# A change to a kernel

A Trainium2 kernel in raw Bass. Each change is traced through the code before it is run; then its result is given, and at the end why.

## The inputs

From the reference program:

~~~python
kernel_name = 'mk_seq_preln_d1_jaxref_r8_aaf74a'
_drawn_inputs = setup_inputs
def setup_inputs(seed: int=0):
    np.random.seed(seed)
    _w = jnp.asarray
    def _L0_attn_setup():
        import jax, jax.numpy as jnp
        import numpy as np
        import math
        N_HEADS, D_HEAD, D_MODEL = (16, 64, 128)
        B, S = (4, 256)
        NEG_MASK = -100000.0
        key = jax.random.key(seed)
        ks = jax.random.split(key, 9)
        bound = math.sqrt(6.0 / (D_MODEL + D_HEAD))
        def w(k):
            return jax.random.uniform(k, (N_HEADS, D_MODEL, D_HEAD), jnp.float32, -bound, bound)
        return {'x': jax.random.normal(ks[0], (B, S, D_MODEL), jnp.float32), 'Q_w': w(ks[1]), 'Q_b': jnp.zeros((N_HEADS, D_HEAD), jnp.float32), 'K_w': w(ks[2]), 'K_b': jnp.zeros((N_HEADS, D_HEAD), jnp.float32), 'V_w': w(ks[3]), 'V_b': jnp.zeros((N_HEADS, D_HEAD), jnp.float32), 'O_w': jax.random.uniform(ks[4], (N_HEADS, D_HEAD, D_MODEL), jnp.float32, -bound, bound), 'O_b': jnp.zeros((D_MODEL,), jnp.float32)}
    _L0_attn_in = _L0_attn_setup()
    def _L0_ffn_setup():
        import jax, jax.numpy as jnp
        import numpy as np
        E = 8
        H = 128
        D = 128
        TOP_K = 2
        key = jax.random.key(seed)
        k0, k1, k2, k3 = jax.random.split(key, 4)
        x = jax.random.normal(k0, (1, 256, H), dtype=jnp.float32)
        router_w = jax.random.normal(k1, (E, H), dtype=jnp.float32) * (1.0 / np.sqrt(H))
        up_proj = jax.random.normal(k2, (E, H, 2 * D), dtype=jnp.float32) * (1.0 / np.sqrt(H))
        down_proj = jax.random.normal(k3, (E, D, H), dtype=jnp.float32) * (1.0 / np.sqrt(D))
        return {'x': x, 'router_w': router_w, 'up_proj': up_proj, 'down_proj': down_proj}
    _L0_ffn_in = _L0_ffn_setup()
    _d = {'L0_attn_x': _L0_attn_in['x'], 'L0_attn_Q_w': _L0_attn_in['Q_w'], 'L0_attn_Q_b': _L0_attn_in['Q_b'], 'L0_attn_K_w': _L0_attn_in['K_w'], 'L0_attn_K_b': _L0_attn_in['K_b'], 'L0_attn_V_w': _L0_attn_in['V_w'], 'L0_attn_V_b': _L0_attn_in['V_b'], 'L0_attn_O_w': _L0_attn_in['O_w'], 'L0_attn_O_b': _L0_attn_in['O_b'], 'L0_ffn_router_w': _L0_ffn_in['router_w'], 'L0_ffn_up_proj': _L0_ffn_in['up_proj'], 'L0_ffn_down_proj': _L0_ffn_in['down_proj']}
    _x0 = _d['L0_attn_x']
    _d['L0_attn_x'] = jax.random.normal(jax.random.fold_in(jax.random.key(seed), 1), (4, 512, 128), dtype=_x0.dtype)
    del _x0
    return _d
def setup_inputs(seed=0):
    import zlib
    import numpy as np
    out = dict(_drawn_inputs(seed))
    spreads = {'L0_attn_Q_b': (0.0, 0.1),
     'L0_attn_K_b': (0.0, 0.1),
     'L0_attn_V_b': (0.0, 0.1),
     'L0_attn_O_b': (0.0, 0.1)}
    factors = {}
    for name, (base, spread) in spreads.items():
        noise = np.random.default_rng([zlib.crc32(name.encode()), seed]).standard_normal(out[name].shape)
        drawn = base * np.exp(spread * noise) if base else spread * noise
        out[name] = jnp.asarray(drawn.astype(out[name].dtype))
    for name, factor in factors.items():
        out[name] = (out[name] * factor).astype(out[name].dtype)
    return out
~~~

## The kernel

This version passes the check below. Parts that the changes do not touch are left out, as marked.

~~~python
from contextlib import ExitStack
import concourse.bass as bass
from concourse import mybir
F32 = mybir.dt.float32
F16 = mybir.dt.float16
BF16 = mybir.dt.bfloat16
ALU = mybir.AluOpType
ACT = mybir.ActivationFunctionType
AX_X = mybir.AxisListType.X
P = 128
WS = 16.0
EPS = 1e-5
NEG = -1e30
def build(nc, x, Q_w, Q_b, K_w, K_b, V_w, V_b, O_w, O_b, router_w, up_proj, down_proj, out):
    B, S, D = x.shape
    H, _, DH = Q_w.shape
    E, _, D2 = up_proj.shape
    assert D == P and 2 * DH == P and S == 4 * P and D2 == 2 * P and B == 4
    QT = S // P
    TILES = B * QT
    PAIRS = H // 2
    STEPS = PAIRS * B
    SC = WS * WS * DH ** 0.5
    VW = DH + 1
    VAL, MAX, ROW, EXP, ATT, STORE = 2, 2, 3, 4, 5, 6
    x_t = x.rearrange("b (t p) d -> p (b t) d", p=P)
    out_t = out.rearrange("b (t p) d -> p (b t) d", p=P)
    with ExitStack() as ctx:
        def sem(name):
            return ctx.enter_context(nc.semaphore(name))
        ARENA = 53000
        arena = ctx.enter_context(nc.sbuf_tensor("arena", [P, ARENA], F32))
        at = [0]
# ... lines 34 to 38 left out
        def f32(a, *shape):
            n = 1
            for k in shape:
                n *= k
            v = arena[:, a:a + n]
            return v if len(shape) == 1 else v.rearrange(*names(shape), **sizes(shape))
# ... lines 45 to 55 left out
        identf = f32(cut(P), P)
        mask = f16(cut(S // 2), S, dt=BF16)
        cols = f32(cut(32), 4, PAIRS)
        routh = f16(cut(E // 2), E)
        routl = f16(cut(E // 2), E)
        stats = f32(cut(TILES * 6), TILES, 6)
        mv = f32(cut(TILES * 2), TILES, 2)
        rstd = f32(cut(TILES), TILES)
        xTh = f16(cut(TILES * P // 2), TILES * P)
        xTl = f16(cut(TILES * P // 2), TILES * P)
        wqh, wql, wkh, wkl, wvh, wvl = (f16(cut(H * DH // 2), PAIRS, P) for _ in range(6))
# ... lines 67 to 70 left out
        ATh = f16(at_at, PAIRS, B, S)
        ATl = f16(at_at + PAIRS * TILES * P // 2, PAIRS, B, S)
        stack_at = cut(4 * 2 * 4 * S // 2)
        KLO, KHI, QHL, QSH = range(4)
        stack = f16(stack_at, 4, 4, 2, S)
        src_at = cut(2 * 4 * S // 2)
# ... lines 77 to 87 left out
        bias = f32(cut(4), 3)
        An = f32(cut(S), QT, P)
        xraw = f32(at_at, TILES, P)
        wraw = [f32(at_at + TILES * P + i * H * DH, PAIRS, P) for i in range(3)]
        xn = f32(at_at + TILES * P + 3 * H * DH, TILES, P)
        small = f32(at_at + 2 * TILES * P + 3 * H * DH, P)
        raw2 = f32(later_at, 4 * 1024)
        oraw = raw2[:, 0:PAIRS * P]
        upraw = raw2[:, 1024:1024 + E * D2]
        dnraw = raw2[:, 3072:3072 + E * P]
        w2_at = later_at + 4096
# ... lines 99 to 109 stand in the diff
        hl = f16(ph_at + 4 * S // 2, 4, S)
# ... lines 111 to 117 stand in the diff
        st_b = bank[2:4]
        sn_b = bank[4:6]
        o_b = bank[6:8]
        x_in = [sem(f"x_in{b}") for b in range(B)]
        w_in = [sem(f"w_in{i}") for i in range(3)]
        small_in = sem("small_in")
        ident_done, const_done = sem("ident_done"), sem("const_done")
        stat_done, ln_done = sem("stat_done"), sem("ln_done")
        sd_done, rs_done = sem("sd_done"), sem("rs_done")
        xt_mm, xh_done, xl_done = sem("xt_mm"), sem("xh_done"), sem("xl_done")
        cols_mm, cols_done = sem("cols_mm"), sem("cols_done")
        wh_done, wl_done = sem("wh_done"), sem("wl_done")
# ... lines 130 to 132 left out
        dup_done = [sem("dup_done0"), sem("dup_done1")]
        shift_in = [sem("shift_in0"), sem("shift_in1")]
        sn_mm, max_done, mt_mm, mrow_done = sem("sn_mm"), sem("max_done"), sem("mt_mm"), sem("mrow_done")
        st_mm, exp_done, tri_done = sem("st_mm"), sem("exp_done"), sem("tri_done")
        pha_done, phd_done, pl_done = sem("pha_done"), sem("phd_done"), sem("pl_done")
        av_mm, rec_done, norm_done = sem("av_mm"), sem("rec_done"), sem("norm_done")
        at_mm, ath_done, atl_done = sem("at_mm"), sem("ath_done"), sem("atl_done")
# ... lines 140 to 145 stand in the diff
        rout_mm, chain, gexp_in, gexp_done, gate_done = (
            sem("rout_mm"), sem("chain"), sem("gexp_in"), sem("gexp_done"), sem("gate_done"))
        up_mm, sil_done, h_done, hh_done, hl_done = (
            sem("up_mm"), sem("sil_done"), sem("h_done"), sem("hh_done"), sem("hl_done"))
        dn_mm, acc_done, out_done = sem("dn_mm"), sem("acc_done"), sem("out_done")
# ... lines 151 to 156 left out
        def wait(eng, s, value):
            if not isinstance(value, int) or value > 0:
                eng.wait_ge(s, value)
        def live(n):
            k, c = n
            return not isinstance(k, int) or 0 <= B * k + c < STEPS
        def minus(n, d):
            return (n[0], n[1] - d)
        def where(n):
            k, c = n
            return k + c // B, c % B
        def pipeline(eng, step, between=None):
            for c in range(STORE):
                if between:
                    between(c)
                step((0, c))
            with eng.Fori(1, PAIRS - 1) as k:
# ... lines 174 to 182 stand in the diff
                    step((e, c))
            for c in range(lag):
                step((E, c))
# ... lines 186 to 188 left out
        PH_ACT = [0, 1, 2, 4]
        def ph_wait(eng, n, u):
            if u in PH_ACT:
                eng.wait_ge(pha_done, count(n, len(PH_ACT), PH_ACT.index(u) + 1))
            else:
                rest = [w for w in range(5) if w not in PH_ACT]
# ... lines 195 to 203 left out
        def _(sp):
            def load_x(b):
                sp.dma_start(xraw[:, QT * b:QT * b + QT, :], x_t[:, QT * b:QT * b + QT, :]).then_inc(x_in[b], 16)
            def load_w(i):
                sp.dma_start(wraw[i].rearrange("p a (h d) -> p (a h) d", h=2),
# ... lines 209 to 220 stand in the diff
            def step(s):
                m = minus(s, ROW)
                if live(m):
                    sp.wait_ge(mrow_done, count(m, 1, 1))
                    sp.dma_start(stack[DH:DH + 1, m[1] % 4, QSH, :, :].rearrange("p h (t q) -> p (h t) q", t=QT),
                                 mrow[0:8, m[1] % 2, :]).then_inc(shift_in[m[1] % 2], 16)
                if live(s):
                    r, p = s[1] % 4, s[1] % 2
                    if isinstance(s[0], int):
                        sp.wait_ge(lo_done, count(s, 2, 2))
                    wait(sp, st_mm, count(s, 5, -15))
                    for h in range(2):
                        own = slice(DH * h, DH * h + DH)
# ... lines 234 to 248 stand in the diff
            sp.wait_ge(out_done, 16 * B)
        @block.gpsimd
        def _(pool):
# ... lines 252 to 254 left out
            g.memset(identf, 0.0).then_inc(ident_done, 1)
# ... lines 256 to 266 left out
            for kind in (KLO, QSH):
                g.memset(arena[DH:P, stack_at:stack_at + 8 * 2 * S].rearrange("p (r k n) -> p r k n", r=4, k=4)[:, :, kind, :],
                         0.0).then_inc(ident_done, 1)
            pool.wait_ge(ident_done, 8)
            for h in range(2):
                g.memset(stack[DH:DH + 1, :, KLO, h, :], SC).then_inc(ident_done, 1)
# ... lines 273 to 278 stand in the diff
                    pool.wait_ge(exp_done, count(m, 5, w + 1))
                if live(n):
                    if u == 0:
                        wait(pool, av_mm, count(n, 2, -2))
                    ph_wait(pool, n, u)
                    g.tensor_tensor(Pl[:, n[1] % 2, u, :], P32[:, (5 * n[1] + u) % 4, :], Ph[:, n[1] % 2, u, :],
                                    ALU.subtract).then_inc(pl_done, 1)
                if live(m):
# ... lines 287 to 293 left out
                    g.affine_select(out=v, in_=v, compare_op=ALU.is_ge, fill=0.0, base=0, pattern=pattern,
                                    channel_multiplier=-1).then_inc(tri_done, 1)
            def step(s):
                m, n = minus(s, EXP), minus(s, EXP + 1)
                low_then_tri((n, 3), (m, 0))
                low_then_tri((n, 4), (m, 1))
# ... lines 300 to 308 stand in the diff
                    wait(pool, dn_mm, count(n, 1, -3))
                    g.tensor_tensor(hl[:, n[1] % 4, :], h32[:, n[1] % 2, :], hh[:, n[1] % 4, :],
                                    ALU.subtract).then_inc(hl_done, 1)
            for c in range(B):
                moe((0, c))
            with pool.Fori(1, E) as e:
                for c in range(B):
                    moe((e, c))
        @block.scalar
        def _(act):
            a = nc.scalar
# ... lines 320 to 353 stand in the diff
                wait(act, pl_done, count(m, 5, u - 3))
                a.activation(P32[:, idx % 4, :], st_b[idx % 2][:, :], ACT.Exp, scale=1.0 / SC).then_inc(exp_done, 1)
            def high(m, u):
                idx = 5 * m[1] + u
                if u == PH_ACT[0]:
                    wait(act, av_mm, count(m, 2, -2))
                act.wait_ge(tri_done, count(m, 5, u + 1))
                a.activation(Ph[:, m[1] % 2, u, :], P32[:, idx % 4, :], ACT.Identity).then_inc(pha_done, 1)
            def step(s):
# ... lines 363 to 393 left out
                if live(t):
                    a.activation(ATh[:, k, b, :], proj_b[1][:, :], ACT.Identity,
                                 bias=bias[:, 2:3]).then_inc(ath_done, 1)
# ... lines 397 to 401 left out
            def halves_high(s, i):
                r = s[1] % 2
                if s[1] % B == 0 and i == 0:
                    act.wait_ge(qkbias_done, where(s)[0] + 1)
                act.wait_ge(proj_mm, count(s, 2, i + 1))
                if i == 0:
                    wait(act, dup_done[r], halfcount(s, 96, 0))
                a.activation(halves[:, r, (2, 1)[i], :], proj_b[i][:, :], ACT.Identity,
# ... lines 410 to 425 stand in the diff
                a.activation(sil[:, n[1] % 2, :], bank[n[1] % 2][:, :], ACT.Silu, scale=1.0 / WS).then_inc(sil_done, 1)
            def hhigh(n):
                act.wait_ge(h_done, count(n, 1, 1))
                wait(act, dn_mm, count(n, 1, -3))
                a.activation(hh[:, n[1] % 4, :], h32[:, n[1] % 2, :], ACT.Identity).then_inc(hh_done, 1)
            def moe(n):
                if live(n):
                    silu(n)
# ... lines 434 to 440 stand in the diff
            links = [0]
            def link(ins):
# ... lines 443 to 492 stand in the diff
                    wait(dve, mt_mm, count(m, 1, -1))
                dve.wait_ge(sn_mm, count(m, 5, g + 1))
                idx = 5 * m[1] + g
                wait(dve, max_done, count(m, 8, ([0] + SN_CUM)[g]))
                v.memset(dummy[:, 3:4], 0.0)
                for h, i, first in SN[g]:
# ... lines 499 to 507 left out
            def halves_low(s, i):
                hi, lo = ((2, 3), (1, 0))[i]
# ... lines 510 to 515 left out
            def step(s):
# ... lines 517 to 561 left out
                if live(t):
                    dve.wait_ge(ath_done, count(t, 1, 1))
                    v.scalar_tensor_tensor(ATl[:, k0(t), t[1] % B, :], proj_b[1][:, :], bias[:, 2:3],
                                           ATh[:, k0(t), t[1] % B, :], ALU.add, ALU.subtract).then_inc(atl_done, 1)
                if live(w):
                    maxima(w, 4)
            def k0(n):
# ... lines 569 to 630 stand in the diff
                    wait(dve, hl_done, count(n, 1, -1))
                    dve.wait_ge(sil_done, count(n, 1, 1))
                    v.tensor_tensor(h32[:, n[1] % 2, :], bank[2 + n[1] % 2][:, :], sil[:, n[1] % 2, :],
                                    ALU.mult).then_inc(h_done, 1)
                m = minus(n, 2)
                if live(m):
                    e, b = where(m)
                    dve.wait_ge(dn_mm, count(m, 1, 1))
# ... lines 639 to 648 stand in the diff
                pe.matmul(dst, ah, bh, start=first, stop=False)
                pe.matmul(dst, ah, bl, start=False, stop=False)
                return pe.matmul(dst, al, bh, start=False, stop=last)
            def x_transposed(b):
                pe.wait_ge(ln_done, QT * (b + 1))
                for t in range(QT):
                    mm = pe.transpose(bank[XT_BANK[b]][:, P * t:P * t + P], xn[:, QT * b + t, :], identf)
                mm.then_inc(xt_mm, 1)
            pe.wait_ge(ident_done, 3)
# ... lines 658 to 669 stand in the diff
                    wait(pe, vl_done, count(s, 1, -VAL))
                else:
                    wait(pe, atl_done, count(s, 1, -STORE))
                if i == 0:
                    wait(pe, lo_done, count(s, 2, -1))
                else:
                    wait(pe, lo_done, count(s, 2, 0))
                if isinstance(s[0], int) and s[0] == 0:
                    pe.wait_ge(xl_done, b + 1)
                    pe.wait_ge(wl_done, i + 1)
                rows = slice(S * b, S * b + S)
                wh, wl = ((wqh, wql), (wkh, wkl))[i]
                three(proj_b[i][:, :], wh[:, k, :], wl[:, k, :], xTh[:, rows], xTl[:, rows]).then_inc(proj_mm, 1)
            def values(v):
                k, b = where(v)
                s = (v[0], v[1] + VAL)
# ... lines 686 to 692 stand in the diff
                mm.then_inc(v_mm, 1)
            def scores_t(m, u):
# ... lines 695 to 697 left out
                wait(pe, exp_done, count(m, 5, u - 1))
                for h, j, first in ST[u]:
                    keys, rows = slice(P * j, P * j + P), slice(P * j, S)
                    dst = st_b[idx % 2][:, first:first + S - P * j]
                    st = stack[:, r, :, h]
                    pe.matmul(dst, st[:, KHI, keys], st[:, QHL, rows], start=True, stop=False)
                    mm = pe.matmul(dst, st[:, KLO, keys], st[:, QSH, rows], start=False, stop=True)
                mm.then_inc(st_mm, 1)
            def scores_n(m, g):
                idx, r = 5 * m[1] + g, m[1] % 4
                if g == 0:
                    pe.wait_ge(dup_done[m[1] % 2], halfcount(m, 96, 96))
                if g == 1:
                    wait(pe, mrow_done, count(m, 1, 0))
                wait(pe, max_done, count(m, 8, ([-2, 0] + SN_CUM)[g]))
                for h, i, first in SN[g]:
                    st = stack[:, r, :, h]
                    mm = pe.matmul(sn_b[idx % 2][:, first:first + P * (i + 1)], st[:, QHL, P * i:P * i + P],
                                   st[:, KHI, 0:P * (i + 1)], start=True, stop=True)
                mm.then_inc(sn_mm, 1)
            def attend(m, h):
# ... lines 719 to 721 left out
                for i in range(QT):
                    dst = o_b[h][:, VW * i:VW * i + VW]
                    for j in range(i + 1):
                        vh, vl = Vh[:, m[1] % 4, j, h, :], Vl[:, m[1] % 4, j, h, :]
                        ph, pl = p_block(Ph, m, h, j, i), p_block(Pl, m, h, j, i)
                        pe.matmul(dst, ph, vh, start=(j == 0), stop=False)
                        pe.matmul(dst[:, 0:DH], ph, vl, start=False, stop=False)
                        mm = pe.matmul(dst, pl, vh, start=False, stop=(j == i))
# ... lines 730 to 742 stand in the diff
                    scores_n(w, 1)
                if live(s):
# ... lines 745 to 750 stand in the diff
                    scores_n(w, 2)
                if live(m):
                    scores_t(m, 2)
                if live(t):
                    pe.wait_ge(norm_done, count(t, 2, 2))
                    wait(pe, lo_done, count(s, 2, 2) if live(s) else 2 * STEPS)
                    wait(pe, atl_done, count(t, 1, 0))
# ... lines 758 to 763 stand in the diff
                    scores_t(m, 3)
                if live(a):
                    attend(a, 0)
                if live(w):
# ... lines 768 to 803 stand in the diff
                    three(bank[2 * i + n[1] % 2][:, :], uph[:, e, cs], upl[:, e, cs],
                          xTh[:, rows], xTl[:, rows]).then_inc(up_mm, 1)
            def down(m):
                e, b = where(m)
                pe.wait_ge(hl_done, count(m, 1, 1))
# ... lines 809 to 815 stand in the diff
                if live(n):
                    up(n)
                m = minus(n, 2)
# ... lines 819 to 826 stand in the diff
def kernel(**inputs):
    import numpy as _np
# ... lines 829 to 844 left out
~~~

## The check

Each version is built for the chip and then run in the instruction-level simulator with its race detector on. The run must end, and the outputs must be finite and agree with the reference within bounds. A version can fail by a data race, a semaphore race, a deadlock, NaN or inf, wrong values, a read of memory that it has not written, or a refusal by the build. The simulator fills memory that was never written with NaN and refuses most reads of bytes that still belong to an earlier tile.

## Change 1, to the kernel above

~~~diff
--- before.py
+++ after.py
@@ -99,11 +99,10 @@
         oh, ol = (f16(w2_at + i * 512, PAIRS, P) for i in range(2))
         uph, upl = (f16(w2_at + 1024 + i * 1024, E, D2) for i in range(2))
         dnh, dnl = (f16(w2_at + 3072 + i * 512, E, P) for i in range(2))
-        x1 = f32(stack_at + 4096 + P, TILES, P)
+        x1 = f32(stack_at + 2048 + P, TILES, P)
         xn2 = f32(src_at, TILES, P)
         xres = f32(stack_at, TILES, P)
         obb = f32(stack_at + 2048, P)
-        xob = f32(stack_at + 2048 + P, TILES, P)
         sil = f32(p32_at, 2, S)
         h32 = f32(p32_at + 2 * S, 2, S)
         hh = f16(ph_at, 4, S)
@@ -111,7 +110,10 @@
         gl_at = ph_at + 4 * S
         G = [f32(gl_at + i * TILES * E, TILES, E) for i in range(8)]
         g1 = [f32(gl_at + 8 * TILES * E + i * TILES, TILES) for i in range(4)]
-        assert gl_at + 8 * TILES * E + 4 * TILES < at[0] and stack_at + 3 * TILES * P + P <= src_at
+        assert gl_at + 8 * TILES * E + 4 * TILES < at[0] and stack_at + 2 * TILES * P + P <= src_at
+        OUT_BANK = [0, 4, 0, 4]
+        ROUT_BANK = [5, 4]
+        X2_BANK = [2, 3, 6, 7]
         XT_BANK = [6, 7, 2, 3]
         bank = [ctx.enter_context(nc.psum_tensor(f"bank{i}", [P, 512], F32)) for i in range(8)]
         proj_b = bank[0:2]
@@ -140,6 +142,7 @@
         x2_in, w2_in = sem("x2_in"), [sem(f"w2_in{i}") for i in range(3)]
         w2h_done, w2l_done = sem("w2h_done"), sem("w2l_done")
         xob_done = sem("xob_done")
+        wvs_done, wvl_done = sem("wvs_done"), sem("wvl_done")
         o_mm, x1_done = sem("o_mm"), sem("x1_done")
         stat2_done, sd2_done, rs2_done, ln2_done = sem("stat2_done"), sem("sd2_done"), sem("rs2_done"), sem("ln2_done")
         x2t_mm, x2h_done, x2l_done = sem("x2t_mm"), sem("x2h_done"), sem("x2l_done")
@@ -174,9 +177,13 @@
                 for c in range(STORE - B, STORE):
                     step((k, c))
             for c in range(STORE - B, STORE + B):
+                if between:
+                    between(B * (PAIRS - 1) + c)
                 step((PAIRS - 1, c))
-        def pipeline_moe(eng, step, lag):
+        def pipeline_moe(eng, step, lag, between=None):
             for c in range(B):
+                if between:
+                    between(c)
                 step((0, c))
             with eng.Fori(1, E) as e:
                 for c in range(B):
@@ -209,12 +216,12 @@
                              (Q_w, K_w, V_w)[i].rearrange("h m d -> m h d")).then_inc(w_in[i], 16)
             load_x(0)
             load_w(0)
+            load_w(1)
+            load_x(1)
             sp.dma_start(small[0:8, :], Q_b.rearrange("(a h) d -> a (h d)", h=2)).then_inc(small_in, 16)
             sp.dma_start(small[8:16, :], K_b.rearrange("(a h) d -> a (h d)", h=2)).then_inc(small_in, 16)
             sp.dma_start(small[16:24, :], V_b.rearrange("(a h) d -> a (h d)", h=2)).then_inc(small_in, 16)
             sp.dma_start(small[24:32, :], router_w).then_inc(small_in, 16)
-            load_x(1)
-            load_w(1)
             load_x(2)
             load_x(3)
             load_w(2)
@@ -234,15 +241,25 @@
                         sp.dma_start(stack[0:DH, r, 0:3, h, :], halves[own, p, 0:3, :]).then_inc(dup_done[p], 16)
                         sp.dma_start(stack[0:DH, r, QSH, h, :], halves[own, p, 2, :]).then_inc(dup_done[p], 16)
                         sp.dma_start(stack[DH:P, r, 1:3, h, :], halves[own, p, 1:4:2, :]).then_inc(dup_done[p], 16)
+            def prepare(c):
+                if c == 2:
+                    sp.dma_start(oraw.rearrange("p (a m) -> p a m", a=PAIRS),
+                                 O_w.rearrange("(a h) d m -> (h d) a m", h=2)).then_inc(w2_in[0], 16)
+                if c in (4, 5):
+                    half = slice(E // 2 * (c - 4), E // 2 * (c - 3))
+                    sp.dma_start(upraw.rearrange("p (e n) -> p e n", e=E)[:, half, :],
+                                 up_proj[half].rearrange("e h n -> h e n")).then_inc(w2_in[1], 16)
+                if c == STEPS:
+                    sp.dma_start(dnraw.rearrange("p (e n) -> p e n", e=E),
+                                 down_proj.rearrange("e h n -> h e n")).then_inc(w2_in[2], 16)
+                if c == STEPS + 1:
+                    sp.wait_ge(st_mm, 5 * (STEPS - 3))
+                    sp.dma_start(xres[:, :, :], x_t).then_inc(x2_in, 16)
+                if c == STEPS + 2:
+                    sp.wait_ge(st_mm, 5 * (STEPS - 2))
+                    sp.dma_start(obb[:, :], O_b.rearrange("(a m) -> a m", a=1).broadcast_to([P, D])).then_inc(x2_in, 16)
             sp.wait_ge(const_done, 1)
-            pipeline(sp, step)
-            sp.wait_ge(av_mm, 2 * STEPS)
-            sp.dma_start(oraw.rearrange("p (a m) -> p a m", a=PAIRS),
-                         O_w.rearrange("(a h) d m -> (h d) a m", h=2)).then_inc(w2_in[0], 16)
-            sp.dma_start(xres[:, :, :], x_t).then_inc(x2_in, 16)
-            sp.dma_start(obb[:, :], O_b.rearrange("(a m) -> a m", a=1).broadcast_to([P, D])).then_inc(x2_in, 16)
-            sp.dma_start(upraw.rearrange("p (e n) -> p e n", e=E), up_proj.rearrange("e h n -> h e n")).then_inc(w2_in[1], 16)
-            sp.dma_start(dnraw.rearrange("p (e n) -> p e n", e=E), down_proj.rearrange("e h n -> h e n")).then_inc(w2_in[2], 16)
+            pipeline(sp, step, prepare)
             for b in range(B):
                 sp.wait_ge(acc_done, 4 * B * (E - 1) + 4 * (b + 1))
                 sp.dma_start(out_t[:, QT * b:QT * b + QT, :], x1[:, QT * b:QT * b + QT, :]).then_inc(out_done, 16)
@@ -273,6 +290,10 @@
             pool.wait_ge(ident_done, 10)
             g.memset(dummy[:, 1:2], 0.0).then_inc(const_done, 1)
             pool.wait_ge(const_done, 1)
+            pool.wait_ge(wvs_done, 1)
+            pool.wait_ge(wh_done, 3)
+            g.tensor_tensor(wvl.rearrange("p a n -> p (a n)"), wraw[2].rearrange("p a n -> p (a n)"),
+                            wvh.rearrange("p a n -> p (a n)"), ALU.subtract).then_inc(wvl_done, 1)
             def low_then_tri(lo, mask_of):
                 (n, u), (m, w) = lo, mask_of
                 if live(m):
@@ -300,9 +321,6 @@
                 for u in range(3):
                     low_then_tri((m, u), (m, u + 2))
             pipeline(pool, step)
-            pool.wait_ge(x2_in, 32)
-            for t in range(TILES):
-                g.tensor_tensor(xob[:, t, :], xres[:, t, :], obb[:, :], ALU.add).then_inc(xob_done, 1)
             def moe(n):
                 if live(n):
                     pool.wait_ge(hh_done, count(n, 1, 1))
@@ -320,34 +338,59 @@
             act.wait_ge(ident_done, 1)
             a.activation(dummy[:, 0:1], dummy[:, 0:1], ACT.Sqrt).then_inc(cols_done, 1)
             def weights_high(i):
+                src = wraw[i].rearrange("p a n -> p (a n)")
                 act.wait_ge(w_in[i], 16)
-                a.activation((wqh, wkh, wvh)[i].rearrange("p a n -> p (a n)"), wraw[i].rearrange("p a n -> p (a n)"),
+                a.activation((wqh, wkh, wvh)[i].rearrange("p a n -> p (a n)"), src,
                              ACT.Identity, scale=WS).then_inc(wh_done, 1)
-            def root(b):
-                act.wait_ge(stat_done, 9 * (b + 1))
-                a.activation(rstd[:, QT * b:QT * b + QT], rstd[:, QT * b:QT * b + QT], ACT.Sqrt).then_inc(sd_done, 1)
+                if i == 2:
+                    a.activation(src, src, ACT.Identity, scale=WS).then_inc(wvs_done, 1)
+            def normalise(b, src, dst, ready, done):
+                act.wait_ge(ready, 2 * (b + 1))
+                for t in range(QT * b, QT * b + QT):
+                    a.activation(dst[:, t, :], src[:, t, :], ACT.Identity, bias=mv[:, t, 0:1],
+                                 scale=rstd[:, t:t + 1]).then_inc(done, 1)
+            def root(b, ready, done):
+                act.wait_ge(ready, 9 * (b + 1))
+                a.activation(rstd[:, QT * b:QT * b + QT], rstd[:, QT * b:QT * b + QT], ACT.Sqrt).then_inc(done, 1)
             def x_high(b):
                 act.wait_ge(xt_mm, b + 1)
                 a.activation(xTh[:, S * b:S * b + S], bank[XT_BANK[b]][:, :], ACT.Identity).then_inc(xh_done, 1)
-            root(0)
+            root(0, stat_done, sd_done)
+            normalise(0, xraw, xn, rs_done, ln_done)
             weights_high(0)
             x_high(0)
             act.wait_ge(cols_mm, 1)
             a.activation(cols.rearrange("p a n -> p (a n)"), bank[4][:, 0:32], ACT.Identity, scale=WS).then_inc(cols_done, 1)
             act.wait_ge(cols_done, 2)
             a.activation(routh, cols[:, 3, :], ACT.Identity).then_inc(cols_done, 1)
-            root(1)
-            x_high(1)
             weights_high(1)
+            root(1, stat_done, sd_done)
+            normalise(1, xraw, xn, rs_done, ln_done)
             def prepare(c):
                 if c == 1:
-                    root(2)
+                    x_high(1)
                     weights_high(2)
+                    root(2, stat_done, sd_done)
+                    normalise(2, xraw, xn, rs_done, ln_done)
                 if c == 2:
                     x_high(2)
-                    root(3)
+                    root(3, stat_done, sd_done)
+                    normalise(3, xraw, xn, rs_done, ln_done)
                 if c == 3:
                     x_high(3)
+                if c == 5:
+                    later_high(0)
+                if c == STEPS + 2:
+                    later_high(1)
+                if c == STEPS + 3:
+                    later_high(2)
+                if c == STEPS + 5:
+                    root(0, stat2_done, sd2_done)
+                    normalise(0, x1, xn2, rs2_done, ln2_done)
+            def later_high(i):
+                raw, dst = ((oraw, oh), (upraw, uph), (dnraw, dnh))[i]
+                act.wait_ge(w2_in[i], (16, 32, 16)[i])
+                a.activation(dst.rearrange("p a n -> p (a n)"), raw, ACT.Identity, scale=WS).then_inc(w2h_done, 1)
             def expo(m, u):
                 idx = 5 * m[1] + u
                 act.wait_ge(st_mm, count(m, 5, u + 1))
@@ -410,16 +453,24 @@
                              bias=bias[:, i:i + 1]).then_inc(hi_done, 1)
             act.wait_ge(const_done, 1)
             pipeline(act, step, prepare)
-            for i, (raw, dst) in enumerate(((oraw, oh), (upraw, uph), (dnraw, dnh))):
-                act.wait_ge(w2_in[i], 16)
-                a.activation(dst.rearrange("p a n -> p (a n)"), raw, ACT.Identity, scale=WS).then_inc(w2h_done, 1)
-            for b in range(B):
-                act.wait_ge(stat2_done, 9 * (b + 1))
-                a.activation(rstd[:, QT * b:QT * b + QT], rstd[:, QT * b:QT * b + QT], ACT.Sqrt).then_inc(sd2_done, 1)
+            def x2_high(b):
                 act.wait_ge(x2t_mm, b + 1)
-                a.activation(xTh[:, S * b:S * b + S], bank[2 + b % 2][:, :], ACT.Identity).then_inc(x2h_done, 1)
-            act.wait_ge(gexp_in, 1)
-            a.activation(G[2], G[1], ACT.Exp).then_inc(gexp_done, 1)
+                a.activation(xTh[:, S * b:S * b + S], bank[X2_BANK[b]][:, :], ACT.Identity).then_inc(x2h_done, 1)
+            def gate_exp(i):
+                tiles = slice(TILES // 2 * i, TILES // 2 * i + TILES // 2)
+                act.wait_ge(gexp_in, i + 1)
+                a.activation(G[2][:, tiles, :], G[1][:, tiles, :], ACT.Exp, scale=1.0 / WS).then_inc(gexp_done, 1)
+            x2_high(0)
+            for b in range(1, B):
+                root(b, stat2_done, sd2_done)
+                normalise(b, x1, xn2, rs2_done, ln2_done)
+                if b < B - 1:
+                    x2_high(b)
+            gate_exp(0)
+            def prepare2(c):
+                if c == 2:
+                    x2_high(B - 1)
+                    gate_exp(1)
             def silu(n):
                 act.wait_ge(up_mm, count(n, 2, 1))
                 wait(act, h_done, count(n, 1, -1))
@@ -434,7 +485,7 @@
                 m = minus(n, 1)
                 if live(m):
                     hhigh(m)
-            pipeline_moe(act, moe, 1)
+            pipeline_moe(act, moe, 1, prepare2)
         @block.vector
         def _(dve):
             v = nc.vector
@@ -443,50 +494,76 @@
                 links[0] += 1
                 ins.then_inc(chain, 1)
                 dve.wait_ge(chain, links[0])
-            def layernorm_stats(b, src, done):
+            def statistics(b, src, done):
                 for t in range(QT * b, QT * b + QT):
                     v.bn_stats(stats[:, t, :], src[:, t, :]).then_inc(done, 1)
+                dve.wait_ge(done, 9 * b + QT)
+                for t in range(QT * b, QT * b + QT):
+                    v.bn_aggr(mv[:, t, :], stats[:, t, :]).then_inc(done, 1)
+                dve.wait_ge(done, 9 * b + 2 * QT)
+                v.tensor_scalar(rstd[:, QT * b:QT * b + QT], mv[:, QT * b:QT * b + QT, 1], EPS, None,
+                                ALU.add).then_inc(done, 1)
+            def inverse(b, root_done, done):
+                tiles = slice(QT * b, QT * b + QT)
+                dve.wait_ge(root_done, b + 1)
+                v.reciprocal(rstd[:, tiles], rstd[:, tiles]).then_inc(done, 1)
+                dve.wait_ge(done, 2 * b + 1)
+                v.scalar_tensor_tensor(mv[:, tiles, 0], mv[:, tiles, 0], -1.0, rstd[:, tiles],
+                                       ALU.mult, ALU.mult).then_inc(done, 1)
             def layernorm(b):
-                tiles = slice(QT * b, QT * b + QT)
                 dve.wait_ge(x_in[b], 16)
-                layernorm_stats(b, xraw, stat_done)
-                dve.wait_ge(stat_done, 9 * b + QT)
-                for t in range(QT * b, QT * b + QT):
-                    v.bn_aggr(mv[:, t, :], stats[:, t, :]).then_inc(stat_done, 1)
-                dve.wait_ge(stat_done, 9 * b + 2 * QT)
-                v.tensor_scalar(rstd[:, tiles], mv[:, tiles, 1], EPS, None, ALU.add).then_inc(stat_done, 1)
-                dve.wait_ge(sd_done, b + 1)
-                v.reciprocal(rstd[:, tiles], rstd[:, tiles]).then_inc(rs_done, 1)
-                dve.wait_ge(rs_done, b + 1)
-                for t in range(QT * b, QT * b + QT):
-                    v.tensor_scalar(xn[:, t, :], xraw[:, t, :], mv[:, t, 0:1], rstd[:, t:t + 1],
-                                    ALU.subtract, ALU.mult).then_inc(ln_done, 1)
+                statistics(b, xraw, stat_done)
+                inverse(b, sd_done, rs_done)
             def x_low(b):
                 dve.wait_ge(xh_done, b + 1)
                 v.tensor_tensor(xTl[:, S * b:S * b + S], bank[XT_BANK[b]][:, :], xTh[:, S * b:S * b + S],
                                 ALU.subtract).then_inc(xl_done, 1)
             def weights_low(i):
-                hi, lo = ((wqh, wql), (wkh, wkl), (wvh, wvl))[i]
+                hi, lo = ((wqh, wql), (wkh, wkl))[i]
                 dve.wait_ge(wh_done, 1 + i)
                 v.scalar_tensor_tensor(lo.rearrange("p a n -> p (a n)"), wraw[i].rearrange("p a n -> p (a n)"), WS,
                                        hi.rearrange("p a n -> p (a n)"), ALU.mult, ALU.subtract).then_inc(wl_done, 1)
             layernorm(0)
             x_low(0)
             weights_low(0)
+            weights_low(1)
             layernorm(1)
-            x_low(1)
-            weights_low(1)
             dve.wait_ge(cols_done, 3)
             v.tensor_tensor(routl, cols[:, 3, :], routh, ALU.subtract).then_inc(cols_done, 1)
             def prepare(c):
                 if c == 1:
+                    x_low(1)
                     layernorm(2)
-                    weights_low(2)
                 if c == 2:
                     x_low(2)
                     layernorm(3)
                 if c == 3:
                     x_low(3)
+                if c == 5:
+                    later_low(0)
+                if c == STEPS + 2:
+                    later_low(1)
+                if c == STEPS + 3:
+                    later_low(2)
+                    dve.wait_ge(x2_in, 32)
+                    v.tensor_tensor(xres, xres, obb.unsqueeze(1).broadcast_to([P, TILES, P]), ALU.add).then_inc(xob_done, 1)
+                if c == STEPS + 5:
+                    residual(0)
+                    inverse(0, sd2_done, rs2_done)
+            def later_low(i):
+                raw, hi, lo = ((oraw, oh, ol), (upraw, uph, upl), (dnraw, dnh, dnl))[i]
+                dve.wait_ge(w2h_done, i + 1)
+                v.scalar_tensor_tensor(lo.rearrange("p a n -> p (a n)"), raw, WS, hi.rearrange("p a n -> p (a n)"),
+                                       ALU.mult, ALU.subtract).then_inc(w2l_done, 1)
+            def residual(b):
+                tiles = slice(QT * b, QT * b + QT)
+                dve.wait_ge(o_mm, QT * (b + 1))
+                if b == 0:
+                    dve.wait_ge(xob_done, 1)
+                v.scalar_tensor_tensor(x1[:, tiles, :], bank[OUT_BANK[b]][:, :].rearrange("p (t d) -> p t d", t=QT),
+                                       1.0 / (WS * WS), xres[:, tiles, :], ALU.mult, ALU.add).then_inc(x1_done, 1)
+                dve.wait_ge(x1_done, b + 1)
+                statistics(b, x1, stat2_done)
             def maxima(m, g):
                 r = m[1] % 2
                 if g == 0:
@@ -569,62 +646,54 @@
                 return where(n)[0]
             dve.wait_ge(const_done, 1)
             pipeline(dve, step, prepare)
-            for i, (raw, hi, lo) in enumerate(((oraw, oh, ol), (upraw, uph, upl), (dnraw, dnh, dnl))):
-                dve.wait_ge(w2h_done, i + 1)
-                v.scalar_tensor_tensor(lo.rearrange("p a n -> p (a n)"), raw, WS, hi.rearrange("p a n -> p (a n)"),
-                                       ALU.mult, ALU.subtract).then_inc(w2l_done, 1)
-            dve.wait_ge(xob_done, TILES)
-            for b in range(B):
-                tiles = slice(QT * b, QT * b + QT)
-                dve.wait_ge(o_mm, QT * (b + 1))
-                v.scalar_tensor_tensor(x1[:, tiles, :], bank[b % 2][:, :].rearrange("p (t d) -> p t d", t=QT),
-                                       1.0 / (WS * WS), xob[:, tiles, :], ALU.mult, ALU.add).then_inc(x1_done, 1)
-                dve.wait_ge(x1_done, b + 1)
-                layernorm_stats(b, x1, stat2_done)
-                dve.wait_ge(stat2_done, 9 * b + QT)
-                for t in range(QT * b, QT * b + QT):
-                    v.bn_aggr(mv[:, t, :], stats[:, t, :]).then_inc(stat2_done, 1)
-                dve.wait_ge(stat2_done, 9 * b + 2 * QT)
-                v.tensor_scalar(rstd[:, tiles], mv[:, tiles, 1], EPS, None, ALU.add).then_inc(stat2_done, 1)
-                dve.wait_ge(sd2_done, b + 1)
-                v.reciprocal(rstd[:, tiles], rstd[:, tiles]).then_inc(rs2_done, 1)
-                dve.wait_ge(rs2_done, b + 1)
-                for t in range(QT * b, QT * b + QT):
-                    v.tensor_scalar(xn2[:, t, :], x1[:, t, :], mv[:, t, 0:1], rstd[:, t:t + 1],
-                                    ALU.subtract, ALU.mult).then_inc(ln2_done, 1)
+            def x2_low(b):
                 dve.wait_ge(x2h_done, b + 1)
-                v.tensor_tensor(xTl[:, S * b:S * b + S], bank[2 + b % 2][:, :], xTh[:, S * b:S * b + S],
+                v.tensor_tensor(xTl[:, S * b:S * b + S], bank[X2_BANK[b]][:, :], xTh[:, S * b:S * b + S],
                                 ALU.subtract).then_inc(x2l_done, 1)
-            def over_e(t):
-                return t.unsqueeze(2).broadcast_to([P, TILES, E])
-            dve.wait_ge(rout_mm, TILES)
-            link(v.tensor_scalar(G[0], bank[7][:, 0:TILES * E].rearrange("p (t e) -> p t e", e=E),
-                                 1.0 / WS, None, ALU.mult))
+            def gates(i):
+                n = TILES // 2
+                tiles = slice(n * i, n * i + n)
+                logit, shifted, ex, first, cand, second, rest, order = (t[:, tiles, :] for t in G)
+                top, top2, best, total = (t[:, tiles] for t in g1)
+                logit = bank[ROUT_BANK[i]][:, 0:E * n].rearrange("p (t e) -> p t e", e=E)
+                def over_e(t):
+                    return t.unsqueeze(2).broadcast_to([P, n, E])
+                dve.wait_ge(rout_mm, n * (i + 1))
+                link(v.tensor_reduce(top, logit, AX_X, ALU.max))
+                v.tensor_tensor(shifted, logit, over_e(top), ALU.subtract).then_inc(gexp_in, 1)
+                dve.wait_ge(gexp_in, i + 1)
+                link(v.scalar_tensor_tensor(cand, shifted, 0.0, order, ALU.is_ge, ALU.mult))
+                link(v.tensor_reduce(best, cand, AX_X, ALU.max))
+                link(v.tensor_tensor(first, cand, over_e(best), ALU.is_ge))
+                link(v.scalar_tensor_tensor(rest, first, NEG, shifted, ALU.mult, ALU.add))
+                link(v.tensor_reduce(top2, rest, AX_X, ALU.max))
+                link(v.tensor_tensor(cand, rest, over_e(top2), ALU.is_ge))
+                link(v.tensor_tensor(cand, cand, order, ALU.mult))
+                link(v.tensor_reduce(best, cand, AX_X, ALU.max))
+                link(v.tensor_tensor(second, cand, over_e(best), ALU.is_ge))
+                link(v.tensor_tensor(first, first, second, ALU.add))
+                dve.wait_ge(gexp_done, i + 1)
+                link(v.tensor_tensor(ex, ex, first, ALU.mult))
+                link(v.tensor_reduce(total, ex, AX_X, ALU.add))
+                link(v.reciprocal(total, total))
+                v.scalar_tensor_tensor(G[0][:, tiles, :], ex, 1.0 / (WS * WS), over_e(total),
+                                       ALU.mult, ALU.mult).then_inc(gate_done, 1)
             for e in range(E):
                 v.memset(G[7][:, :, e], float(E - e)).then_inc(chain, 1)
             links[0] += E
-            link(v.tensor_reduce(g1[0], G[0], AX_X, ALU.max))
-            link(v.tensor_tensor(G[1], G[0], over_e(g1[0]), ALU.subtract))
-            v.tensor_copy(G[6], G[1]).then_inc(gexp_in, 1)
-            dve.wait_ge(gexp_in, 1)
-            def pick(values, onehot):
-                link(v.tensor_reduce(g1[1], values, AX_X, ALU.max))
-                link(v.tensor_tensor(G[4], values, over_e(g1[1]), ALU.is_ge))
-                link(v.tensor_tensor(G[4], G[4], G[7], ALU.mult))
-                link(v.tensor_reduce(g1[2], G[4], AX_X, ALU.max))
-                link(v.tensor_tensor(onehot, G[4], over_e(g1[2]), ALU.is_ge))
-            pick(G[6], G[3])
-            link(v.tensor_scalar(G[5], G[3], NEG, None, ALU.mult))
-            link(v.tensor_tensor(G[6], G[6], G[5], ALU.add))
-            pick(G[6], G[5])
-            link(v.tensor_tensor(G[3], G[3], G[5], ALU.add))
-            dve.wait_ge(gexp_done, 1)
-            link(v.tensor_tensor(G[4], G[2], G[3], ALU.mult))
-            link(v.tensor_reduce(g1[1], G[4], AX_X, ALU.add))
-            link(v.tensor_scalar(g1[2], g1[1], WS * WS, None, ALU.mult))
-            link(v.reciprocal(g1[3], g1[2]))
-            v.tensor_tensor(G[0], G[4], over_e(g1[3]), ALU.mult).then_inc(gate_done, 1)
-            dve.wait_ge(gate_done, 1)
+            x2_low(0)
+            for b in range(1, B):
+                residual(b)
+                inverse(b, sd2_done, rs2_done)
+                if b < B - 1:
+                    x2_low(b)
+            dve.wait_ge(chain, links[0])
+            gates(0)
+            def prepare2(c):
+                if c == 2:
+                    x2_low(B - 1)
+                    gates(1)
+                    dve.wait_ge(gate_done, 2)
             def moe(n):
                 if live(n):
                     dve.wait_ge(up_mm, count(n, 2, 2))
@@ -639,10 +708,10 @@
                     wait(dve, acc_done, count(m, 4, -8))
                     for t in range(QT):
                         tile = QT * b + t
-                        v.scalar_tensor_tensor(x1[:, tile, :], bank[4 + m[1] % 2][:, P * t:P * t + P],
+                        v.scalar_tensor_tensor(x1[:, tile, :], bank[6 + m[1] % 2][:, P * t:P * t + P],
                                                G[0][:, tile, bass.ds(e, 1)], x1[:, tile, :],
                                                ALU.mult, ALU.add).then_inc(acc_done, 1)
-            pipeline_moe(dve, moe, 2)
+            pipeline_moe(dve, moe, 2, prepare2)
         @block.tensor
         def _(pe):
             def three(dst, ah, al, bh, bl, first=True, last=True):
@@ -658,12 +727,24 @@
             x_transposed(0)
             pe.wait_ge(small_in, 64)
             pe.transpose(bank[4][:, 0:32], small[0:32, :], identf[0:32, 0:32]).then_inc(cols_mm, 1)
-            x_transposed(1)
             def prepare(c):
                 if c == 2:
                     pe.wait_ge(cols_done, 2)
-                if c in (2, 3):
+                if c in (1, 2, 3):
                     x_transposed(c)
+            def project_out(s, t):
+                if not isinstance(s[0], int) or B * s[0] + s[1] < STEPS + STORE - B + 1:
+                    return
+                b = B * s[0] + s[1] - (STEPS + STORE - B + 1)
+                if t == 0:
+                    pe.wait_ge(w2l_done, 1)
+                    pe.wait_ge(atl_done, STEPS - B + b + 1)
+                    wait(pe, x1_done, b - 1)
+                for c in range(PAIRS):
+                    tok = slice(P * t, P * t + P)
+                    mm = three(bank[OUT_BANK[b]][:, P * t:P * t + P], ATh[:, c, b, tok], ATl[:, c, b, tok],
+                               oh[:, c, :], ol[:, c, :], first=(c == 0), last=(c == PAIRS - 1))
+                mm.then_inc(o_mm, 1)
             def project(s, i):
                 k, b = where(s)
                 if i == 0:
@@ -686,7 +767,7 @@
                 pe.wait_ge(lo_done, count(s, 2, 1) if live(s) else 2 * STEPS)
                 wait(pe, vl_done, count(v, 1, 0))
                 if isinstance(v[0], int) and v[0] == 0:
-                    pe.wait_ge(wl_done, 3)
+                    pe.wait_ge(wvl_done, 1)
                 for t in range(QT):
                     tok = slice(S * b + P * t, S * b + P * t + P)
                     mm = three(proj_b[0][:, P * t:P * t + P], xTh[:, tok], xTl[:, tok], wvh[:, k, :], wvl[:, k, :])
@@ -730,13 +811,13 @@
                 mm.then_inc(av_mm, 1)
             def step(s):
                 v, w, x, m, a, t = (minus(s, d) for d in (VAL, MAX, ROW, EXP, ATT, STORE))
+                if live(w):
+                    scores_n(w, 0)
+                if live(s):
+                    project(s, 0)
                 if live(x):
                     pe.wait_ge(max_done, count(x, 8, 8))
                     pe.transpose(sn_b[(5 * x[1] + 4) % 2][0:8, 0:P], mneg[:, x[1] % 2, :], identf).then_inc(mt_mm, 1)
-                if live(w):
-                    scores_n(w, 0)
-                if live(s):
-                    project(s, 0)
                 if live(m):
                     scores_t(m, 0)
                 if live(w):
@@ -745,6 +826,7 @@
                     project(s, 1)
                 if live(m):
                     scores_t(m, 1)
+                project_out(s, 0)
                 if live(v):
                     values(v)
                 if live(w):
@@ -758,6 +840,7 @@
                     for q in range(QT):
                         mm = pe.transpose(proj_b[1][:, P * q:P * q + P], An[:, q, :], identf)
                     mm.then_inc(at_mm, 1)
+                project_out(s, 1)
                 if live(w):
                     scores_n(w, 3)
                 if live(m):
@@ -768,36 +851,48 @@
                     scores_n(w, 4)
                 if live(a):
                     attend(a, 1)
+                project_out(s, 2)
                 if live(m):
                     scores_t(m, 4)
+                project_out(s, 3)
             pipeline(pe, step, prepare)
-            pe.wait_ge(w2l_done, 1)
-            pe.wait_ge(atl_done, STEPS)
-            pe.wait_ge(mrow_done, STEPS)
+            def x2_transposed(b):
+                pe.wait_ge(ln2_done, QT * (b + 1))
+                for t in range(QT):
+                    mm = pe.transpose(bank[X2_BANK[b]][:, P * t:P * t + P], xn2[:, QT * b + t, :], identf)
+                mm.then_inc(x2t_mm, 1)
             def router(b):
-                pe.wait_ge(ln2_done, QT * (b + 1))
-                wait(pe, x2l_done, b - 1)
-                for t in range(QT):
-                    mm = pe.transpose(bank[2 + b % 2][:, P * t:P * t + P], xn2[:, QT * b + t, :], identf)
-                mm.then_inc(x2t_mm, 1)
                 pe.wait_ge(x2l_done, b + 1)
+                if b == B // 2:
+                    pe.wait_ge(x1_done, B)
                 for t in range(QT * b, QT * b + QT):
                     tok = slice(P * t, P * t + P)
-                    three(bank[7][:, E * t:E * t + E], xTh[:, tok], xTl[:, tok], routh, routl).then_inc(rout_mm, 1)
-            for b in range(B):
-                wait(pe, x1_done, b - 1)
-                for t in range(QT):
-                    for c in range(PAIRS):
-                        tok = slice(P * t, P * t + P)
-                        mm = three(bank[b % 2][:, P * t:P * t + P], ATh[:, c, b, tok], ATl[:, c, b, tok],
-                                   oh[:, c, :], ol[:, c, :], first=(c == 0), last=(c == PAIRS - 1))
-                    mm.then_inc(o_mm, 1)
-                if b:
-                    router(b - 1)
-            router(B - 1)
+                    a = E * (t % (TILES // 2))
+                    three(bank[ROUT_BANK[b // 2]][:, a:a + E], xTh[:, tok], xTl[:, tok], routh, routl).then_inc(rout_mm, 1)
+            pe.wait_ge(mrow_done, STEPS)
+            pe.wait_ge(exp_done, 5 * STEPS)
+            x2_transposed(0)
+            last = (PAIRS - 1, STORE + B)
+            project_out(last, 0)
+            project_out(last, 1)
+            x2_transposed(1)
+            router(0)
+            project_out(last, 2)
+            project_out(last, 3)
+            x2_transposed(2)
+            router(1)
+            def prepare2(c):
+                if c == 1:
+                    router(2)
+                if c == 2:
+                    x2_transposed(B - 1)
+                if c == 3:
+                    router(B - 1)
             def up(n):
                 e, b = where(n)
                 rows = slice(S * b, S * b + S)
+                if isinstance(e, int) and e == 0:
+                    pe.wait_ge(x2l_done, b + 1)
                 wait(pe, h_done, count(n, 1, -1))
                 for i in range(2):
                     cs = slice(P * i, P * i + P)
@@ -809,7 +904,7 @@
                 wait(pe, acc_done, count(m, 4, -4))
                 for t in range(QT):
                     tok = slice(P * t, P * t + P)
-                    mm = three(bank[4 + m[1] % 2][:, tok], hh[:, m[1] % 4, tok], hl[:, m[1] % 4, tok],
+                    mm = three(bank[6 + m[1] % 2][:, tok], hh[:, m[1] % 4, tok], hl[:, m[1] % 4, tok],
                                dnh[:, e, :], dnl[:, e, :])
                 mm.then_inc(dn_mm, 1)
             def moe(n):
@@ -819,8 +914,7 @@
                 if live(m):
                     down(m)
             pe.wait_ge(w2l_done, 3)
-            pe.wait_ge(x1_done, B)
-            pipeline_moe(pe, moe, 2)
+            pipeline_moe(pe, moe, 2, prepare2)
 _INS = ['L0_attn_x', 'L0_attn_Q_w', 'L0_attn_Q_b', 'L0_attn_K_w', 'L0_attn_K_b', 'L0_attn_V_w', 'L0_attn_V_b',
         'L0_attn_O_w', 'L0_attn_O_b', 'L0_ffn_router_w', 'L0_ffn_up_proj', 'L0_ffn_down_proj']
 _OUTS = [((4, 512, 128), 'float32')]
~~~

### Trace

1. Hunks in order.
 - `x1` moves to `stack_at + 2048 + P`; `xob` goes and the assert follows.
 - `OUT_BANK`, `ROUT_BANK` and `X2_BANK` are added, with `wvs_done` and `wvl_done`.
 - `pipeline` and `pipeline_moe` call `between` at more trips.
 - SP reorders its loads and spreads the later loads over `prepare`.
 - Pool makes `wvl`; the `xob` loop goes.
 - ACT takes over normalisation and `later_high`, with x2 and gate work split.
 - DVE gets `statistics`, `inverse`, `later_low`, `residual`, `x2_low` and `gates(i)`; the down banks become 6 and 7.
 - PE gets `project_out`, a later mt transpose, split routers, and loses `pe.wait_ge(x1_done, B)`.

2. Trips. STORE=6, B=4, PAIRS=8, STEPS=32. The head runs c=0..5. The tail `range(2, 10)` at k=7 is steps 30..37 and calls `between(28 + c)`, so 30..37. SP uses 2, 4, 5, 32, 33, 34; ACT and DVE use 1, 2, 3, 5, 34, 35, 37. All are reached once.

3. First layernorm counts. `statistics` adds 4+4+1=9 to `stat_done`, and `root` waits `9 * (b + 1)`. `inverse` adds 2 per b, waits 2b+1 between its instructions, and `normalise` waits 2(b+1). `mv[...,0]` becomes -mean*rstd, so Identity(rstd*x + bias) is right.

4. Start-up deadlock? ACT at c=1 runs `x_high(1)` (needs PE `x_transposed(1)` at c=1, `ln_done` 8 from before the pipeline), then `root(2)`. DVE at c=1 runs `x_low(1)`, then `layernorm(2)`, meeting `root(2)` and then `normalise(2)`. PE at c=2 needs `ln_done` 12, already produced. Bank 7 is not attended before step 5, banks 2 and 3 not before step 4. No cycle.

5. `wvl`. ACT writes `wvh`, then scales `wraw[2]` in place. Pool waits `wvs_done` 1 and `wh_done` 3 and subtracts in SBUF, legal for Pool. `const_done` is incremented before those waits. `values` waits `wvl_done`. ATh at k=4 covers wraw[2] words 4096..5120, far behind that wait. Closed.

6. Early later-weights. `oraw` is loaded at SP c=2 and `oh` written at ACT c=5. The line defining `later_at` is left out. A rough sum of visible buffers plus two 8192-word AT halves and the usual V, P and row buffers gives about 43000 words; 8192 more fits in 53000, which suits a dedicated region but does not prove it. `w2_in[1]` receives two DMAs and is waited at 32, the full count.

7. Does the `xres` load overwrite a live stack slot? A slot is 2048 words. xres is slot 0, last used by step 28. SP waits `st_mm` 145 = 29*5, so step 28 has been read. obb is in slot 1, last used by step 29, with wait 150. x1 spans 2176..4224: slot 1, and tile 15 in slot 2, first written by `residual(3)`. SP blocking at c=33 needs PE step 32, which needs the shift row of 28 from SP step 31. At c=34 it needs the shift row of 29 from SP step 32. Neither closes a cycle.

8. xres add: DVE waits `x2_in` 32, both DMAs complete, then adds in place with a [P,16,P] broadcast of obb, both operands starting at partition 0. `residual(0)` waits `xob_done` 1.

9. `project_out`: threshold 35, so b=0,1,2 at steps 35,36,37 and b=3 with `last` = 28+10 = 38. `atl_done` 29+b is met by DVE step 34+b. Bank 0 at step 35: the last `values(31)` was at 33, its DVE reader precedes ATl of 28 at DVE step 34, so 29 covers it. Bank 4 at step 36: scores 156 and 158 use it; the transpose of 31 at step 34 waits `max_done` 8*31+8. The row transpose of 30 into bank 4 is covered by `mrow_done` 31 in `scores_n(31,1)`. Reuse: b=2 waits `x1_done` 1, b=3 waits 2.

10. Moved mt transpose. x=w-1, target bank (5x+4)%2; `scores_n(w,0)` targets (5x+5)%2, the other one. `scores_n(w,1)` shares the target and waits `mrow_done` of x. DVE's g=0 wait `mt_mm` offset -1 asks only for the transpose of w-2. No cycle.

11. Step 37. DVE: `residual(0)` needs `o_mm` 4 from PE step 35, then `inverse(0)` needs `sd2_done` from ACT's prepare(37), then `normalise(0)` writes xn2 over `halves`. Their DMAs were awaited by PE through `dup_done`, before `o_mm`. PE step 37 waits `x1_done` 1, given before DVE's own step 37. Closed.

12. After the pipeline. PE: x2t(0) into bank 2 after `exp_done` 160; out(3) t=0,1; x2t(1) into bank 3; router(0) into bank 5 after `mrow_done` 32; out(3) t=2,3; x2t(2) into bank 6, free since `norm_done` 64; router(1). DVE: x2_low(0), residual(1), x2_low(1), residual(2), x2_low(2), residual(3) on `o_mm` 16, gates(0) on `rout_mm` 8. ACT's order matches. Every wait looks backward.

13. Removed `x1_done` B: is up(0) safe on bank 0, which holds out(2)? x2t(2) waited `ln2_done` 12, which follows `residual(2)`. Bank 2 is covered by `x2l_done` 1. up(1) uses bank 1 (`atl_done` 32) and bank 3 (`x2l_done` 2). router(2) in bank 4 waits `x1_done` 4. down(0) in bank 6 follows up(2), which waits `x2l_done` 3; down(1) in bank 7 follows router(3), which waits 4.

14. MoE deadlock? ACT c=2 waits `gexp_in` 2, from gates(1), needing router(3) at PE c=3. Before it PE moe(2) needs `h_done` 1 and `hl_done` 1, produced from DVE moe(0), ACT moe(1) (`hhigh(0)`) and Pool. All precede the block, so it resolves. DVE's first accumulation follows `gate_done` 2.

15. `gates`. Only one input of each tensor_tensor is in PSUM. `shifted` keeps the factor WS and ACT uses scale 1/WS. `(shifted >= 0) * order` with best picks the lowest index; NEG masks it, the second pick is alike. The final ex/(256*total) equals the old gate. The order memsets add E to `chain`, and `links[0]` is raised and waited before gates(0). G[7] lies over the P buffers, whose readers ended before the last `av_mm`, on which the normalisation depends. gates(0) and gates(1) use disjoint tiles.

16. Weighing. No printed line yields a fault. The riskiest new access is the write of up(0) to bank 0 without the old wait; it closes through `pe.wait_ge(ln2_done, QT * (b + 1))` at b=2. The residual uncertainty is the unseen `later_at`, used much earlier than before. The forecast is a pass.

Verdict before the run: it passes the check (chance of passing: 86 in 100).

### Result

The version passed the check.

## Why change 1 passed

A near version failed with a data race:

~~~text
PsumBankConflict: PSUM bank conflict (core 0): DVE READ(bank5) and the earlier PE WRITE(bank5) both use PSUM bank 5, partitions 0-31, and nothing orders them: the earlier instruction is PE instruction #3879 and engine DVE is only synchronized with PE instructions through #3861.
Prior Instruction I-4914 :  PE Matmult out=[dt.float32@bank5_set+88:[[512, 128], [1, 8]]] in=[dt.float16@arena_set+832:[[106000, 128], [1, 8]], dt.float16@arena_set+4592:[[106000, 128], [1, 128]]] start_tensor_calc=False stop_tensor_calc=True tile_size=(128, 128) tile_position=(0, 0)  update:S[rout_mm]++1
[cut]
~~~

From that version to this one:

~~~diff
--- before.py
+++ after.py
@@ -113,4 +113,5 @@
         assert gl_at + 8 * TILES * E + 4 * TILES < at[0] and stack_at + 2 * TILES * P + P <= src_at
         OUT_BANK = [0, 4, 0, 4]
+        ROUT_BANK = [5, 4]
         X2_BANK = [2, 3, 6, 7]
         XT_BANK = [6, 7, 2, 3]
@@ -655,5 +656,5 @@
                 logit, shifted, ex, first, cand, second, rest, order = (t[:, tiles, :] for t in G)
                 top, top2, best, total = (t[:, tiles] for t in g1)
-                logit = bank[5][:, E * n * i:E * n * i + E * n].rearrange("p (t e) -> p t e", e=E)
+                logit = bank[ROUT_BANK[i]][:, 0:E * n].rearrange("p (t e) -> p t e", e=E)
                 def over_e(t):
                     return t.unsqueeze(2).broadcast_to([P, n, E])
@@ -863,7 +864,10 @@
             def router(b):
                 pe.wait_ge(x2l_done, b + 1)
+                if b == B // 2:
+                    pe.wait_ge(x1_done, B)
                 for t in range(QT * b, QT * b + QT):
                     tok = slice(P * t, P * t + P)
-                    three(bank[5][:, E * t:E * t + E], xTh[:, tok], xTl[:, tok], routh, routl).then_inc(rout_mm, 1)
+                    a = E * (t % (TILES // 2))
+                    three(bank[ROUT_BANK[b // 2]][:, a:a + E], xTh[:, tok], xTl[:, tok], routh, routl).then_inc(rout_mm, 1)
             pe.wait_ge(mrow_done, STEPS)
             pe.wait_ge(exp_done, 5 * STEPS)
~~~

The easiest break is between DVE's `gates(0)` and PE's later routers. `gates(0)` waits `rout_mm` 8, then reads its logits directly from PSUM. Meanwhile PE reaches `router(2)` in `prepare2(1)`, gated only by `x2l_done` 3 and the `x1_done` wait. Neither says that `gates(0)` has finished reading.

`ROUT_BANK = [5, 4]` makes this safe. Routers 0 and 1 write bank 5 and routers 2 and 3 write bank 4, so no later router write shares `gates(0)`'s bank. `gates(1)` reads bank 4 after `rout_mm` 16, when all writes there are complete. `pe.wait_ge(x1_done, B)` holds `router(2)` until `residual(3)`, the last reader of output bank 4, is done.

The near version put all 16 tiles in bank 5. Its message names a PE matmul of 8 columns at `bank5_set+88`. 88 = 8 × 11, so this is tile 11, the last of `router(2)`. The write updates `rout_mm` and is PE #3879, while DVE is synchronized only through #3861. The DVE reader's instruction is cut, but the numbers place it in `gates(0)`: `up(0)` issues 6 matmuls and `router(2)` 12, so #3861 is 18 before #3879, the last matmul of `router(1)`, which brings `rout_mm` to the 8 that `gates(0)` waits for. Disjoint columns do not help: the message and the Trainium skill's PSUM page both apply the rule per bank and 32-partition quadrant.

On a chip. No chip run of this version is shown, and a pass in the simulator leaves that open.

The trace in hindsight. The forecast was right, but the main risk was only partly closed. Step 13 recorded "router(2) in bank 4 waits x1_done 4", which covers bank 4's earlier readers. Step 15 checked only that the gates use "disjoint tiles". No step asked whether `gates(0)` could still be reading when `router(2)` writes; step 12's bank 5 and step 13's bank 4 supply the answer without stating it. Step 16 ranked `up(0)` on bank 0 first instead.

Step 6 rested on the unseen `later_at`, and the placements behind `halves` in step 11 and `G[7]` in step 15 are also left out. The passing run settles these for the checker.

To carry over. When a PSUM consumer is split so that it starts before all producers have finished, check that later producer writes use another bank or another 32-partition quadrant, or wait for the reader; separate columns of one bank and quadrant are not enough.
